# A change to a kernel

A Trainium2 kernel in raw Bass. Each change is traced through the code before it is run; then its result is given, and at the end why.

## The inputs

The reference program's inputs, by name, type and shape:

~~~text
x: float32 [8, 100, 2048]
ctx_4096: float32 [8, 722, 2048]
g_xattn: float32 [1]
g_ffn: float32 [1]
L0_ffn_qweight: int32 [2048, 1536]
L0_ffn_weight_scale: float32 [2048, 1]
L0_ffn_weight_zero_point: float32 [2048, 1]
L0_ffn_bias: float32 [2048]
~~~

## The kernel

This version passes the check below. Parts that the changes do not touch are left out, as marked.

~~~python
from contextlib import ExitStack
import concourse.bass as bass
from concourse import mybir
F32 = mybir.dt.float32
F32R = mybir.dt.float32r
F16 = mybir.dt.float16
I32 = mybir.dt.int32
U16 = mybir.dt.uint16
ALU = mybir.AluOpType
ACT = mybir.ActivationFunctionType
AX = mybir.AxisListType
EPS = 1e-5
X_SCALE = 256.0
BIAS16 = 1024 + 32
def flamingo_block(nc, x, ctx_in, g_xattn, g_ffn, qweight, wscale, wzero, wbias, out):
    B, R, D = x.shape
    K = ctx_in.shape[1]
    N, WP = qweight.shape
    P = 128
    CH = D // P
    GW = K // 2
    assert K % 2 == 0 and GW <= 512 and R <= P
    ROWS = [P, P, GW - 2 * P] * 2
    FIRST = [0, P, 2 * P, GW, GW + P, GW + 2 * P]
    NT = len(ROWS)
    NCH = D // 512
    G4 = D // 4
    LAST = B - 1
    RING = 5
    AHEAD = 3
    MW = GW + GW % 2
    NB = N // 512
    MT = -(-B * R // P)
    MROWS = [min(P, B * R - m * P) for m in range(MT)]
    RT = 4
    EARLY = (LAST * R) // P
    TAIL = MROWS[-1]
    STRIPS = P // 32
    assert TAIL <= 32 and CH % STRIPS == 0 and EARLY == MT - 2
    with ExitStack() as stack:
        def sb(name, shape, dt=F32):
            return stack.enter_context(nc.sbuf_tensor(name, shape, dt))
        def psum(name, shape):
            return stack.enter_context(nc.psum_tensor(name, shape, F32))
# ... lines 45 to 55 stand in the diff
        xa = sb("xa", [P, D])
        xres = sb("xres", [P, D])
        rows = sb("rows", [P, D])
        E = sb("E", [P, 2, GW])
        pT = sb("pT", [P, NT, R])
        ident = sb("ident", [P, P])
        ident16 = sb("ident16", [P, P], F16)
        fold = sb("fold", [P, 32])
        stats = sb("stats", [P, 2, NCH, 6])
        mr = sb("mr", [P, 2, 2])
        ln = sb("ln", [P, 2, 4])
        half = sb("half", [P, 1])
        soft = sb("soft", [P, 2, 4])
        cent = sb("cent", [P, 2])
        rsum = sb("rsum", [P, 2])
        rs_all = sb("rs_all", [P, MT])
        gates = sb("gates", [P, 2])
        tg = sb("tg", [P, 3])
        def region(par, t, n=1):
            return raw[:, par, t:t + n, :].rearrange("p t d -> p (t d)")
        wraw = [region(0, k)[:, 0:WP].bitcast(I32) for k in range(2)]
        unp = [region(0, 2)[:, k * 1024:(k + 1) * 1024].bitcast(U16).rearrange("p (j g) -> p j g", j=4) for k in range(2)]
        WT = [region(0, 3, 2).bitcast(F16).rearrange("p (c n) -> p c n", c=CH),
# ... lines 79 to 87 stand in the diff
        pv = [psum(f"pv{n}", [P, 512]) for n in range(NCH)]
        T = [psum(f"T{k}", [P, 512]) for k in range(2)] + pv[0:2]
        ACC = [S[:, 0, :], S[:, 1, :]] + [b[:, :] for b in pv]
        NA = len(ACC)
        s_raw = [[sem(f"s_raw{p}{t}") for t in range(NT)] for p in range(2)]
        s_xa0 = sem("s_xa0")
        s_xa = sem("s_xa")
        s_xres = sem("s_xres")
        s_gate = sem("s_gate")
        s_x1out = sem("s_x1out")
# ... lines 98 to 103 stand in the diff
        s_id0 = sem("s_id0")
        s_id = sem("s_id")
        s_half = sem("s_half")
        s_tanh = sem("s_tanh")
        s_turned = [sem(f"s_turned{k}") for k in range(4)]
        s_free = [sem(f"s_free{k}") for k in range(4)]
# ... lines 110 to 117 left out
        s_pvt = sem("s_pvt")
        s_pv = sem("s_pv")
# ... lines 120 to 126 left out
        s_q = sem("s_q")
        s_mid = sem("s_mid")
        s_rows = sem("s_rows")
        s_rs = sem("s_rs")
        s_hi = sem("s_hi")
        s_u1 = sem("s_u1")
        s_u = sem("s_u")
        s_tg = sem("s_tg")
        s_k = sem("s_k")
        s_consts = sem("s_consts")
# ... lines 137 to 139 left out
        s_wn = sem("s_wn")
        s_wt = [sem(f"s_wt{k}") for k in range(RT)]
        s_y = sem("s_y")
        s_acc = sem("s_acc")
        s_e1 = sem("s_e1")
        s_e2 = sem("s_e2")
        s_mul = sem("s_mul")
# ... lines 147 to 154 stand in the diff
        fill("q", 0, 4)
        fill("S", 0, 2 * CH)
        fill("q", 1, 4)
# ... lines 158 to 181 stand in the diff
            def load_ctx(b, t):
                sp.dma_start(raw[0:ROWS[t], b % 2, t, :], ctx_in[b, FIRST[t]:FIRST[t] + ROWS[t], :]).then_inc(s_raw[b % 2][t], 16)
            sp.dma_start(xa[0:R, :], x[0]).then_inc(s_xa0, 16)
            for t in range(NT):
                load_ctx(0, t)
            for k, g in enumerate((g_xattn, g_ffn)):
                sp.dma_start(gates[:, k:k + 1], g.partition_broadcast(P)).then_inc(s_gate, 16)
            for t in range(NT):
                load_ctx(1, t)
            for b in range(2, B):
                for t in range(NT):
                    if t < NT - 1:
                        sp.wait_ge(s_pvt, (b - 2) * (NT - 1) + t + 1)
# ... lines 195 to 217 stand in the diff
                if nb == 0 and m == EARLY:
                    sp.wait_ge(s_x1out, 16 * B)
# ... lines 220 to 248 stand in the diff
        @block.gpsimd
        def _(pool):
            pool.memset(ident[:, :], 0.0).then_inc(s_id0, 1)
            pool.memset(ident16[:, :], 0.0).then_inc(s_id0, 1)
            pool.memset(half[:, :], -0.5).then_inc(s_half, 1)
            pool.wait_ge(s_id0, 2)
            for m in (ident, ident16):
                pool.affine_select(out=m[:, :], in_=m[:, :], compare_op=ALU.not_equal, fill=1.0,
                                   base=0, pattern=[[-1, P]], channel_multiplier=1).then_inc(s_id, 1)
            pool.memset(fold[:, :], 0.0).then_inc(s_fold, 1)
            for k in range(STRIPS):
                pool.wait_ge(s_fold, k + 1)
                pool.affine_select(out=fold[:, :], in_=fold[:, :], compare_op=ALU.not_equal, fill=1.0,
# ... lines 262 to 264 left out
            def rstd(k, b):
# ... lines 266 to 270 left out
                pool.tensor_scalar(vt, mr[0:R, k, 1:2], EPS, None, ALU.add).then_inc(s_var, 1)
                pool.wait_ge(s_var, q + 1)
                pool.tensor_tensor(y0, vt, half[0:R, :], ALU.pow).then_inc(s_pow, 1)
                pool.wait_ge(s_pow, q + 1)
                pool.tensor_tensor(a, y0, y0, ALU.mult).then_inc(s_nt, 1)
                pool.wait_ge(s_nt, q * 3 + 1)
                pool.tensor_tensor(a, a, vt, ALU.mult).then_inc(s_nt, 1)
                pool.wait_ge(s_nt, q * 3 + 2)
                pool.tensor_scalar(c, a, -0.5 * to, 1.5 * to, ALU.mult, ALU.add).then_inc(s_nt, 1)
                pool.wait_ge(s_nt, q * 3 + 3)
                pool.tensor_tensor(mr[0:R, k, 1:2], y0, c, ALU.mult).then_inc(s_rstd[k], 1)
            def next_x(b):
                f = bank("q", b - 1, 3)
                pool.wait_ge(s_turned[f[0]], f[1] + 1)
                pool.dma_start(xa[0:R, :], x[b]).then_inc(s_xa, 16)
            def x1_out(i):
                pool.wait_ge(s_x1, i * NCH + NCH)
                pool.dma_start(x1_dram[i], xres[0:R, :]).then_inc(s_x1out, 16)
# ... lines 289 to 294 stand in the diff
                pool.dma_start(xres[0:R, :], x[i]).then_inc(s_xres, 16)
            rstd(0, 0)
            pool.dma_start(xres[0:R, :], x[0]).then_inc(s_xres, 16)
            next_x(1)
            rstd(0, 1)
            for i in range(B):
                if i + 2 < B:
                    next_x(i + 2)
                if i >= 1:
                    x1_out(i - 1)
                    rstd(1, i - 1)
# ... lines 306 to 315 stand in the diff
            def copied(kind, i, f, dst, src, **how):
                k, u = bank(kind, i, f)
                act.wait_ge(s_turned[k], u + 1)
                act.activation(dst, src(T[k]), ACT.Copy, **how).then_inc(s_free[k], 1)
            def queries(b):
                for f in range(4):
                    k, u = bank("q", b, f)
                    act.wait_ge(s_turned[k], u + 1)
                    act.activation(qT[:, 0, 4 * f:4 * f + 4, :], T[k][:, 0:4 * R].rearrange("p (c r) -> p c r", r=R),
                                   ACT.Copy).then_inc(s_qhi, 1)
            def context(b):
                for f in range(2 * CH):
                    k, u = bank("S", b, f)
                    act.wait_ge(s_turned[k], u + 1)
                    act.activation(khi[:, (b * 2 * CH + f) % RING, 0:GW], T[k][:, 0:GW], ACT.Copy).then_inc(s_khi, 1)
            def exps(b):
                if b >= 1:
                    k, u = bank("P", b - 1, 1)
                    act.wait_ge(s_turned[k], u + 1)
                act.wait_ge(s_nmax, b + 1)
                act.activation(E[0:R, :, :], S[0:R, :, 0:GW], ACT.Exp, bias=soft[0:R, b % 2, 0:1],
                               accum_out=soft[0:R, b % 2, 1:2]).then_inc(s_exp, 1)
            def probs(b):
                for f in range(2):
                    k, u = bank("P", b, f)
# ... lines 341 to 352 stand in the diff
                    copied("W", n, f, WT[nb % 2][:, 8 * f:8 * f + 8, rt * P:(rt + 1) * P],
# ... lines 354 to 369 stand in the diff
                    act.wait_ge(s_y, nb * MT)
                act.wait_ge(s_strips, nb + 1)
                act.activation(parts, ACC[(nb * MT + MT - 1) % NA][:, :], ACT.Copy).then_inc(s_parts, 1)
            queries(0)
            context(0)
            act.wait_ge(s_gate, 32)
            act.activation(tg[:, 0:2], gates[:, :], ACT.Tanh).then_inc(s_tanh, 1)
            exps(0)
            queries(1)
# ... lines 379 to 403 stand in the diff
                        weights_dma(n)
        @block.vector
        def _(dve):
            def row_stats(k, b, src):
                for c in range(NCH):
                    dve.bn_stats(stats[0:R, k, c, :], src[0:R, c * 512:(c + 1) * 512]).then_inc(s_stat[k], 1)
                dve.wait_ge(s_stat[k], b * NCH + NCH)
                dve.bn_aggr(mr[0:R, k, :], stats[0:R, k, :, :].rearrange("p a b -> p (a b)")).then_inc(s_aggr[k], 1)
            def ln1_stats(b):
# ... lines 413 to 416 left out
                row_stats(0, b, xa)
            def ln1_norm(b):
                dve.wait_ge(s_rstd[0], b + 1)
                dve.tensor_scalar(xa[0:R, :], xa[0:R, :], mr[0:R, 0, 0:1], mr[0:R, 0, 1:2], ALU.subtract,
                                  ALU.mult).then_inc(s_q, 1)
# ... lines 422 to 424 left out
            def coef(b):
# ... lines 426 to 430 left out
                dve.tensor_scalar(soft[0:R, b % 2, 3:4], soft[0:R, b % 2, 2:3], tg[0:R, 0:1], None, ALU.mult).then_inc(s_coef, 1)
            def residual(i):
                dve.wait_ge(s_xres, 16 * i + 16)
                dve.wait_ge(s_coef, i + 1)
                for n in range(NCH):
                    dve.wait_ge(s_pv, i * NCH + n + 1)
                    piece = xres[0:R, n * 512:(n + 1) * 512]
                    dve.scalar_tensor_tensor(out=piece, in0=pv[n][0:R, :], scalar=soft[0:R, i % 2, 3:4], in1=piece,
                                             op0=ALU.mult, op1=ALU.add).then_inc(s_x1, 1)
            def ln2_stats(i):
                dve.wait_ge(s_x1, i * NCH + NCH)
# ... lines 442 to 449 stand in the diff
            def ln2_scale(i):
                dve.wait_ge(s_mid, i + 1)
                dve.wait_ge(s_rstd[1], i + 1)
# ... lines 453 to 474 stand in the diff
                for j, w in ((0, 0), (2, 1), (3, 2)):
# ... lines 476 to 490 stand in the diff
                if j == 0:
                    dve.wait_ge(s_consts, 2)
                    dve.wait_ge(s_rsin[0], 16)
                if nb == 0 and m == EARLY:
                    dve.wait_ge(s_rsin[1], 16 * (MT - EARLY))
                dve.wait_ge(s_x1t[j % 4], 16 * (j // 4) + 16)
                dve.scalar_tensor_tensor(out=t[0:r, :], in0=cB[0:r, cols], scalar=rs_all[0:r, m:m + 1], in1=t[0:r, :],
                                         op0=ALU.mult, op1=ALU.add).then_inc(s_e1, 1)
                dve.wait_ge(s_e1, j + 1)
                dve.tensor_tensor(t[0:r, :], t[0:r, :], bB[0:r, cols], ALU.add).then_inc(s_e2, 1)
            def after(j):
                nb, m = divmod(j, MT)
                r, cols, o = MROWS[m], slice(nb * 512, (nb + 1) * 512), ot[j % 4]
                if j >= 4:
                    dve.wait_ge(s_out[j % 4], 16 * (j // 4))
                dve.wait_ge(s_y, j + 1)
                dve.tensor_tensor(o[0:r, :], ACC[j % NA][0:r, :], scB[0:r, cols], ALU.mult).then_inc(s_mul, 1)
                dve.wait_ge(s_mul, j + 1)
                dve.wait_ge(s_e2, j + 1)
                dve.tensor_tensor(o[0:r, :], o[0:r, :], x1t[j % 4][0:r, :], ALU.add).then_inc(s_o, 1)
            def queries_lo(b):
                for f in range(4):
                    k, u = bank("q", b, f)
                    dve.wait_ge(s_qhi, 4 * b + f + 1)
                    dve.tensor_tensor(qT[:, 1, 4 * f:4 * f + 4, :], T[k][:, 0:4 * R].rearrange("p (c r) -> p c r", r=R),
                                      qT[:, 0, 4 * f:4 * f + 4, :].bitcast(F32), ALU.subtract).then_inc(s_free[k], 1)
            def context_lo(b, between):
                for f in range(2 * CH):
                    if f in between:
                        between[f]()
                    k, u = bank("S", b, f)
                    slot = (b * 2 * CH + f) % RING
                    dve.wait_ge(s_khi, b * 2 * CH + f + 1)
                    dve.tensor_tensor(klo[:, slot, 0:GW], T[k][:, 0:GW], khi[:, slot, 0:GW].bitcast(F32),
                                      ALU.subtract).then_inc(s_free[k], 1)
# ... lines 526 to 529 left out
            queries_lo(0)
# ... lines 531 to 533 left out
            dve.tensor_scalar(tg[:, 2:3], tg[:, 1:2], 1.0 / X_SCALE, None, ALU.mult).then_inc(s_tg, 1)
            dve.wait_ge(s_tg, 1)
            queries_lo(1)
            for i in range(B):
                if i >= 1:
                    residual(i - 1)
                if i < LAST:
                    context_lo(i + 1, {})
                    row_max(i + 1)
                if i >= 1:
                    ln2_stats(i - 1)
                    ln2_center(i - 1)
                if i + 2 < B:
# ... lines 547 to 584 stand in the diff
            def turn(kind, i, f, blocks):
                k, u = bank(kind, i, f)
                if u >= 1:
                    pe.wait_ge(s_free[k], u)
                for dst, src, n in blocks:
                    last = pe.transpose(dst(T[k]), src, ident[0:n, 0:n])
                last.then_inc(s_turned[k], 1)
            def written(kind, i, f):
                k, u = bank(kind, i, f)
# ... lines 594 to 602 stand in the diff
                    if f < 2 * CH:
                        g, c = divmod(f, CH)
                        if c == 0:
                            for t in range(3):
                                pe.wait_ge(s_raw[b % 2][3 * g + t], 16 * (b // 2) + 16)
                        if b >= 2 and f in (2, 3):
                            pe.wait_ge(s_x1, (b - 2) * NCH + f - 1)
                        turn("S", b, f, [(lambda s, t=t: s[:, t * P:t * P + ROWS[t]],
                                          raw[0:ROWS[t], b % 2, 3 * g + t, c * P:(c + 1) * P], ROWS[t]) for t in range(3)])
                    if f >= AHEAD:
                        e = f - AHEAD
                        g, c = divmod(e, CH)
                        slot = (b * 2 * CH + e) % RING
                        if e == 0:
                            if b >= 1:
                                pe.wait_ge(s_exp, b)
                            for d in range(2, 4):
                                written("q", b, d)
                        pe.wait_ge(s_khi, b * 2 * CH + e + 1)
                        for h in range(2):
                            pe.matmul(S[0:R, g, 0:MW], qT[:, h, c, :], khi[:, slot, :], start=(c == 0 and h == 0), stop=False)
                        written("S", b, e)
                        last = pe.matmul(S[0:R, g, 0:MW], qT[:, 0, c, :], klo[:, slot, :], start=False, stop=(c == CH - 1))
                last.then_inc(s_scores, 1)
            def probs(b):
                pe.wait_ge(s_exp, b + 1)
# ... lines 629 to 639 stand in the diff
                        last = pe.matmul(pv[n][0:R, :], pT[0:ROWS[t], t, :], raw[0:ROWS[t], b % 2, t, n * 512:(n + 1) * 512],
                                         start=(t == 0), stop=(t == NT - 1))
                        if t == NT - 1:
# ... lines 643 to 653 stand in the diff
                    k, u = bank("W", n, f)
                    pe.wait_ge(s_free[k], u)
                    for c in range(8 * f, 8 * f + 8):
                        q, gb = divmod(c, G4 // P)
# ... lines 658 to 677 stand in the diff
                    pe.wait_ge(s_x1, LAST * NCH + j - 1)
# ... lines 679 to 698 stand in the diff
            def add_strips(nb):
                j = nb * MT + MT - 1
                pe.wait_ge(s_parts, nb + 1)
                pe.matmul(ACC[j % NA][0:TAIL, :], fold[:, 0:TAIL], parts, start=True, stop=True).then_inc(s_y, 1)
            pe.wait_ge(s_id, 2)
            pe.wait_ge(s_fold, 1 + STRIPS)
            pe.wait_ge(s_pad, 2)
# ... lines 706 to 729 stand in the diff
                        multiply(nb, m)
                    else:
                        add_strips(nb)
_INS = ["x", "ctx_4096", "g_xattn", "g_ffn", "L0_ffn_qweight", "L0_ffn_weight_scale", "L0_ffn_weight_zero_point", "L0_ffn_bias"]
def kernel(**inputs):
# ... lines 735 to 739 left out
    for name in _INS:
        a = np.ascontiguousarray(inputs[name])
        arrays[f"in_{name}"] = a
        args.append(nc.dram_tensor(f"in_{name}", a.shape, mybir.dt.from_np(a.dtype), kind="ExternalInput").ap())
    shape = np.asarray(inputs["x"]).shape
    args.append(nc.dram_tensor("out_y", shape, F32, kind="ExternalOutput").ap())
# ... lines 746 to 748 left out
~~~

## The check

Each version is built for the chip and then run in the instruction-level simulator with its race detector on. The run must end, and the outputs must be finite and agree with the reference within bounds. A version can fail by a data race, a semaphore race, a deadlock, NaN or inf, wrong values, a read of memory that it has not written, or a refusal by the build. The simulator fills memory that was never written with NaN and refuses most reads of bytes that still belong to an earlier tile.

## Change 1, to the kernel above

~~~diff
--- before.py
+++ after.py
@@ -45,11 +45,13 @@
         def sem(name):
             return stack.enter_context(nc.semaphore(name))
         x1_dram = nc.dram_tensor("x1_scratch", (B, R, D), F32, kind="Internal").ap()
+        rows_dram = nc.dram_tensor("rows_scratch", (B * R, D), F32, kind="Internal").ap()
         rs_dram = nc.dram_tensor("rs_scratch", (B * R, 1), F32, kind="Internal").ap()
         x1_rows = x1_dram.rearrange("b r d -> (b r) d")
         out_rows = out.rearrange("b r n -> (b r) n")
         raw = sb("raw", [P, 2, NT, D])
-        xT = sb("xT", [P, 2, CH, B * R], F16)
+        extra = sb("extra", [P, 6, D])
+        xT_tail = sb("xT_tail", [P, 2, CH, 32], F16)
         qT = sb("qT", [P, 2, CH, R], F32R)
         khi = sb("khi", [P, RING, MW], F32R)
         klo = sb("klo", [P, RING, MW], F32R)
@@ -79,9 +81,10 @@
               region(1, 2, 2).bitcast(F16).rearrange("p (c n) -> p c n", c=CH)]
         wn = [xa[:, k * 1024:(k + 1) * 1024].bitcast(F16) for k in range(2)]
         parts = E[:, :, :].rearrange("p g k -> p (g k)")[:, 0:512]
-        scB = region(0, 5)
-        bB = region(1, 0)
-        cB = region(1, 1)
+        scB, bB, cB = (extra[:, 2 + k, :] for k in range(3))
+        xrow = [xa, extra[:, 5, :]]
+        xT = [b.bitcast(F16).rearrange("p (h c r) -> p h c r", h=2, c=CH)
+              for b in (extra[:, 0, :], extra[:, 1, :], region(0, 5), region(1, 0), region(1, 1), xres[:, :])] + [xT_tail]
         x1t = [region(1, 4)[:, k * 512:(k + 1) * 512] for k in range(4)]
         ot = [region(1, 5)[:, k * 512:(k + 1) * 512] for k in range(4)]
         S = psum("S", [P, 2, 512])
@@ -98,6 +101,8 @@
         s_rsout = sem("s_rsout")
         s_rsin = [sem(f"s_rsin{k}") for k in range(2)]
         s_w = [sem(f"s_w{k}") for k in range(2)]
+        s_rowsout = sem("s_rowsout")
+        s_xrow = [sem(f"s_xrow{k}") for k in range(2)]
         s_scB, s_bB, s_cB = sem("s_scB"), sem("s_bB"), sem("s_cB")
         s_x1t = [sem(f"s_x1t{k}") for k in range(4)]
         s_out = [sem(f"s_out{k}") for k in range(4)]
@@ -147,8 +152,8 @@
         s_o = sem("s_o")
         FILL = {}
         fills = [0] * len(T)
-        def fill(kind, i, n):
-            for f in range(n):
+        def fill(kind, i, n, first=0):
+            for f in range(first, first + n):
                 k = f % 4 if kind == "S" else f % 2
                 FILL[kind, i, f] = k, fills[k]
                 fills[k] += 1
@@ -158,24 +163,31 @@
         for i in range(B):
             if i < LAST:
                 fill("S", i + 1, 2 * CH)
-            else:
-                fill("W", 0, 2)
-                fill("W", 1, 2)
             fill("P", i, 2)
-            if i == LAST:
-                fill("W", 2, 2)
-                fill("W", 3, 2)
-            if i >= 1:
-                fill("x", i - 1, 4)
             if i + 2 < B:
                 fill("q", i + 2, 4)
-        fill("x", LAST, 4)
+            elif i < LAST:
+                fill("x", 0, 4)
+                fill("x", 1, 4)
+                fill("W", 0, 2)
+        fill("W", 1, 2)
+        fill("x", 2, 4)
+        for n in range(2, RT + 1):
+            fill("W", n, 2)
+        fill("x", 3, 4)
+        fill("x", 4, 2)
+        fill("W", RT + 1, 2)
+        fill("x", 4, 2, 2)
+        fill("W", RT + 2, 2)
+        fill("x", 5, 4)
+        fill("x", 6, 1)
+        fill("W", RT + 3, 2)
         def bank(kind, i, f):
             return FILL[kind, i, f]
         def w_tiles_after(nb, m):
-            if nb == 0:
-                return [RT + 2 + m] if RT + 2 + m < 2 * RT else []
-            return [(nb + 1) * RT + m] if nb + 1 < NB and m < RT else []
+            return [(nb + 1) * RT + m] if nb >= 1 and nb + 1 < NB and m < RT else []
+        def batches_for(m):
+            return -(-min(B * R, (m + 1) * P) // R)
         block = stack.enter_context(nc.Block())
         @block.sync
         def _(sp):
@@ -195,23 +207,23 @@
                     else:
                         sp.wait_ge(s_pv, (b - 2) * NCH + NCH)
                     load_ctx(b, t)
+                if b == 3:
+                    sp.dma_start(scB, wscale.rearrange("n o -> (n o)").partition_broadcast(P)).then_inc(s_scB, 16)
+                    sp.dma_start(bB, wbias.partition_broadcast(P)).then_inc(s_bB, 16)
+                    sp.dma_start(cB, wzero.rearrange("n o -> (n o)").partition_broadcast(P)).then_inc(s_cB, 16)
             def load_w(n):
+                if n >= 2:
+                    sp.wait_ge(s_u, n - 1)
                 sp.dma_start(wraw[n % 2], qweight[n * P:(n + 1) * P, :]).then_inc(s_w[n % 2], 16)
-            for n in range(2):
-                sp.wait_ge(s_pvt, (LAST - 1) * (NT - 1) + n + 1)
-                load_w(n)
-            for n in range(2, RT):
-                sp.wait_ge(s_u, n - 1)
-                load_w(n)
-            sp.wait_ge(s_pv, (LAST - 1) * NCH + NCH)
-            sp.dma_start(scB[:, :], wscale.rearrange("n o -> (n o)").partition_broadcast(P)).then_inc(s_scB, 16)
-            sp.wait_ge(s_pvt, LAST * (NT - 1) + 1)
-            sp.dma_start(bB[:, :], wbias.partition_broadcast(P)).then_inc(s_bB, 16)
-            sp.wait_ge(s_pvt, LAST * (NT - 1) + 2)
-            sp.dma_start(cB[:, :], wzero.rearrange("n o -> (n o)").partition_broadcast(P)).then_inc(s_cB, 16)
-            for n in range(RT, RT + 4):
-                sp.wait_ge(s_u, n - 1)
-                load_w(n)
+            def load_rows(m):
+                if m == 0:
+                    k, u = bank("q", LAST, 3)
+                    sp.wait_ge(s_turned[k], u + 1)
+                elif m >= 2:
+                    k, u = bank("x", m - 2, 3)
+                    sp.wait_ge(s_turned[k], u + 1)
+                sp.wait_ge(s_rowsout, 16 * batches_for(m))
+                sp.dma_start(xrow[m % 2][0:MROWS[m], :], rows_dram[m * P:m * P + MROWS[m], :]).then_inc(s_xrow[m % 2], 16)
             def load_x1(j):
                 nb, m = divmod(j, MT)
                 r = MROWS[m]
@@ -220,29 +232,45 @@
                 if j >= 4:
                     sp.wait_ge(s_o, j - 3)
                 sp.dma_start(x1t[j % 4][0:r, :], x1_rows[m * P:m * P + r, nb * 512:(nb + 1) * 512]).then_inc(s_x1t[j % 4], 16)
-            sp.wait_ge(s_pv, B * NCH)
+            load_rows(0)
+            load_rows(1)
+            for n in range(2):
+                sp.wait_ge(s_pvt, (LAST - 1) * (NT - 1) + n + 1)
+                load_w(n)
+            load_rows(2)
+            load_w(2)
+            load_w(3)
+            load_rows(3)
+            load_w(RT)
+            load_w(RT + 1)
+            load_rows(4)
+            load_w(RT + 2)
             sp.wait_ge(s_rsout, 16 * LAST)
             sp.dma_start(rs_all[:, 0:EARLY], rs_dram[0:EARLY * P, :].rearrange("(m p) o -> p (m o)", p=P),
                          allow_slow_non_contiguous=True).then_inc(s_rsin[0], 16)
+            sp.wait_ge(s_pv, B * NCH)
             sp.wait_ge(s_x1out, 16 * LAST)
             for j in range(4):
                 load_x1(j)
+            load_w(RT + 3)
+            load_rows(5)
+            load_rows(6)
+            sp.wait_ge(s_rsout, 16 * B)
+            for k in range(EARLY, MT):
+                sp.dma_start(rs_all[0:MROWS[k], k:k + 1], rs_dram[k * P:k * P + MROWS[k], :],
+                             allow_slow_non_contiguous=True).then_inc(s_rsin[1], 16)
             for nb in range(NB):
                 for m in range(MT):
                     j = nb * MT + m
                     r = MROWS[m]
-                    if nb == 0 and m == 1:
-                        sp.wait_ge(s_rsout, 16 * B)
-                        for k in range(EARLY, MT):
-                            sp.dma_start(rs_all[0:MROWS[k], k:k + 1], rs_dram[k * P:k * P + MROWS[k], :],
-                                         allow_slow_non_contiguous=True).then_inc(s_rsin[1], 16)
                     sp.wait_ge(s_o, j + 1)
                     sp.dma_start(out_rows[m * P:m * P + r, nb * 512:(nb + 1) * 512], ot[j % 4][0:r, :]).then_inc(s_out[j % 4], 16)
                     if j + 4 < NB * MT:
                         load_x1(j + 4)
+                    if nb == 0 and m in (4, 6):
+                        load_w(2 * RT + (m - 4) // 2)
                     for n in w_tiles_after(nb, m):
                         if n + 2 < NB * RT:
-                            sp.wait_ge(s_u, n + 1)
                             load_w(n + 2)
             for k in range(4):
                 sp.wait_ge(s_out[k], 16 * len(range(k, NB * MT, 4)))
@@ -289,6 +317,9 @@
             def rs_out(i):
                 pool.wait_ge(s_rs, i + 1)
                 pool.dma_start(rs_dram[i * R:(i + 1) * R, :], rsum[0:R, i % 2:i % 2 + 1]).then_inc(s_rsout, 16)
+            def rows_out(i):
+                pool.wait_ge(s_rows, i + 1)
+                pool.dma_start(rows_dram[i * R:(i + 1) * R, :], rows[0:R, :]).then_inc(s_rowsout, 16)
             def next_xres(i):
                 pool.wait_ge(s_x1out, 16 * i)
                 pool.wait_ge(s_mid, i)
@@ -306,10 +337,12 @@
                 if i + 2 < B:
                     rstd(0, i + 2)
                 if i >= 1:
+                    next_xres(i)
+                    rows_out(i - 1)
                     rs_out(i - 1)
-                    next_xres(i)
             x1_out(LAST)
             rstd(1, LAST)
+            rows_out(LAST)
             rs_out(LAST)
         @block.scalar
         def _(act):
@@ -341,12 +374,19 @@
                     act.wait_ge(s_turned[k], u + 1)
                     act.activation(pT[:, 3 * f:3 * f + 2, :], T[k][:, 0:2 * R].rearrange("p (t r) -> p t r", r=R), ACT.Copy)
                     act.activation(pT[0:ROWS[2], 3 * f + 2, :], T[k][0:ROWS[2], 2 * R:3 * R], ACT.Copy).then_inc(s_free[k], 1)
-            def rows_hi(b):
-                for f in range(4):
-                    k, u = bank("x", b, f)
+            def rows_hi(m, half):
+                if m == 5:
+                    act.wait_ge(s_x1out, 16 * B)
+                r = MROWS[m]
+                for f in (2 * half, 2 * half + 1):
+                    k, u = bank("x", m, f)
                     act.wait_ge(s_turned[k], u + 1)
-                    act.activation(xT[:, 0, 4 * f:4 * f + 4, b * R:(b + 1) * R],
-                                   T[k][:, 0:4 * R].rearrange("p (c r) -> p c r", r=R), ACT.Copy).then_inc(s_hi, 1)
+                    act.activation(xT[m][:, 0, 4 * f:4 * f + 4, :], T[k][:, :].rearrange("p (c r) -> p c r", r=r),
+                                   ACT.Copy).then_inc(s_hi, 1)
+            def tail_hi():
+                k, u = bank("x", MT - 1, 0)
+                act.wait_ge(s_turned[k], u + 1)
+                act.activation(xT[MT - 1][:, 0, :, :], T[k][:, :].rearrange("p (c r) -> p c r", r=TAIL), ACT.Copy).then_inc(s_hi, 1)
             def weights(n):
                 nb, rt = divmod(n, RT)
                 for f in range(2):
@@ -354,16 +394,13 @@
                            lambda t: t[:, :].bitcast(F16).rearrange("p (c n) -> p c n", n=P), bias=-float(BIAS16))
             def weights_dma(n):
                 nb, rt = divmod(n, RT)
-                if n >= RT + 2:
-                    act.wait_ge(s_wt[(n - 2) % RT], 16 * ((n - 2) // RT))
+                if n >= 2 * RT + 2:
+                    act.wait_ge(s_wt[(n - 2) % RT], 16 * ((n - 2) // RT - 1))
                 act.wait_ge(s_u, n + 1)
                 act.activation(wn[n % 2], unp[n % 2].rearrange("p j g -> p (j g)").bitcast(F16), ACT.Copy,
                                bias=-float(BIAS16)).then_inc(s_wn, 1)
-                if n == RT:
-                    act.wait_ge(s_pvt, LAST * (NT - 1) + 4)
-                if nb >= 2:
-                    act.wait_ge(s_y, (nb - 1) * MT)
-                act.wait_ge(s_wn, n - RT + 1)
+                act.wait_ge(s_y, (nb - 1) * MT)
+                act.wait_ge(s_wn, n - 2 * RT + 1)
                 act.dma_start_transpose(WT[nb % 2][:, :, rt * P:(rt + 1) * P], wn[n % 2]).then_inc(s_wt[rt], 16)
             def strips(nb):
                 if nb >= 1:
@@ -379,25 +416,33 @@
             for i in range(B):
                 if i < LAST:
                     context(i + 1)
-                else:
-                    weights(0)
-                    weights(1)
-                probs(i)
-                if i < LAST:
+                    probs(i)
                     exps(i + 1)
-                else:
-                    weights(2)
-                    weights(3)
-                if i >= 1:
-                    rows_hi(i - 1)
                 if i + 2 < B:
                     queries(i + 2)
-            weights_dma(RT)
-            weights_dma(RT + 1)
-            for nb in range(NB):
+            for m in range(2):
+                for h in range(2):
+                    rows_hi(m, h)
+            weights(0)
+            probs(LAST)
+            weights(1)
+            for h in range(2):
+                rows_hi(2, h)
+            for n in range(2, RT + 1):
+                weights(n)
+            for h in range(2):
+                rows_hi(3, h)
+            rows_hi(4, 0)
+            weights(RT + 1)
+            rows_hi(4, 1)
+            weights(RT + 2)
+            for h in range(2):
+                rows_hi(5, h)
+            tail_hi()
+            strips(0)
+            weights(RT + 3)
+            for nb in range(1, NB):
                 for m in range(MT):
-                    if nb == 0 and m == 3:
-                        rows_hi(LAST)
                     if m == MT - 2:
                         strips(nb)
                     for n in w_tiles_after(nb, m):
@@ -442,8 +487,7 @@
                 row_stats(1, i, xres)
             def ln2_center(i):
                 if i >= 1:
-                    k, u = bank("x", i - 1, 3)
-                    dve.wait_ge(s_turned[k], u + 1)
+                    dve.wait_ge(s_rowsout, 16 * i)
                 dve.wait_ge(s_aggr[1], i + 1)
                 dve.tensor_scalar(rows[0:R, :], xres[0:R, :], mr[0:R, 1, 0:1], None, ALU.subtract, ALU.add,
                                   accum_out=cent[0:R, i % 2:i % 2 + 1]).then_inc(s_mid, 1)
@@ -453,22 +497,29 @@
                 dve.tensor_scalar(rows[0:R, :], rows[0:R, :], mr[0:R, 1, 1:2], None, ALU.mult).then_inc(s_rows, 1)
                 if i >= 2:
                     dve.wait_ge(s_rsout, 16 * (i - 1))
-                dve.tensor_scalar(rsum[0:R, i % 2:i % 2 + 1], cent[0:R, i % 2:i % 2 + 1], mr[0:R, 1, 1:2], None, ALU.mult).then_inc(s_rs, 1)
-            def rows_lo(b):
-                for f in range(4):
-                    k, u = bank("x", b, f)
-                    dve.wait_ge(s_hi, 4 * b + f + 1)
-                    hi, lo = (xT[:, h, 4 * f:4 * f + 4, b * R:(b + 1) * R] for h in range(2))
-                    dve.tensor_tensor(lo, T[k][:, 0:4 * R].rearrange("p (c r) -> p c r", r=R), hi, ALU.subtract).then_inc(s_free[k], 1)
+                dve.tensor_scalar(rsum[0:R, i % 2:i % 2 + 1], cent[0:R, i % 2:i % 2 + 1], mr[0:R, 1, 1:2], -1.0, ALU.mult,
+                                  ALU.mult).then_inc(s_rs, 1)
+            def rows_lo(m, half):
+                r = MROWS[m]
+                for f in (2 * half, 2 * half + 1):
+                    k, u = bank("x", m, f)
+                    dve.wait_ge(s_hi, 4 * m + f + 1)
+                    hi, lo = (xT[m][:, h, 4 * f:4 * f + 4, :] for h in range(2))
+                    dve.tensor_tensor(lo, T[k][:, :].rearrange("p (c r) -> p c r", r=r), hi, ALU.subtract).then_inc(s_free[k], 1)
+            def tail_lo():
+                k, u = bank("x", MT - 1, 0)
+                dve.wait_ge(s_hi, 4 * (MT - 1) + 1)
+                hi, lo = (xT[MT - 1][:, h, :, :] for h in range(2))
+                dve.tensor_tensor(lo, T[k][:, :].rearrange("p (c r) -> p c r", r=TAIL), hi, ALU.subtract).then_inc(s_free[k], 1)
             def unpack(n):
                 dve.wait_ge(s_w[n % 2], 16 * (n // 2) + 16)
                 if n == 0:
                     dve.wait_ge(s_pvt, (LAST - 1) * (NT - 1) + 3)
-                if 2 <= n < RT + 2:
+                if 2 <= n < 2 * RT + 2:
                     k, u = bank("W", n - 2, 1)
                     dve.wait_ge(s_turned[k], u + 1)
-                elif n >= RT + 2:
-                    dve.wait_ge(s_wn, n - 2 - RT + 1)
+                elif n >= 2 * RT + 2:
+                    dve.wait_ge(s_wn, n - 2 - 2 * RT + 1)
                 p = wraw[n % 2].bitcast(U16).rearrange("p (g w h) -> p g w h", w=3, h=2)
                 dve.tensor_scalar(unp[n % 2][:, 1, :], p[:, :, 0, 0], 6, 63, ALU.logical_shift_right,
                                   ALU.bitwise_and).then_inc(s_u1, 1)
@@ -476,15 +527,15 @@
                     dve.tensor_scalar(unp[n % 2][:, j, :], p[:, :, w, 0], 63, 0x6400, ALU.bitwise_and, ALU.bitwise_or)
                 dve.wait_ge(s_u1, n + 1)
                 dve.tensor_scalar(unp[n % 2][:, 1, :], unp[n % 2][:, 1, :], 0x6400, None, ALU.bitwise_or).then_inc(s_u, 1)
-            def constants():
+            def scale_and_bias():
                 dve.wait_ge(s_scB, 16)
-                dve.tensor_scalar(scB[:, :], scB[:, :], tg[:, 2:3], None, ALU.mult).then_inc(s_k, 1)
+                dve.tensor_scalar(scB, scB, tg[:, 2:3], None, ALU.mult).then_inc(s_k, 1)
+                dve.wait_ge(s_bB, 16)
+                dve.tensor_scalar(bB, bB, tg[:, 1:2], None, ALU.mult).then_inc(s_consts, 1)
+            def shares():
                 dve.wait_ge(s_cB, 16)
-                dve.tensor_scalar(cB[:, :], cB[:, :], -1.0, 32.0, ALU.mult, ALU.add).then_inc(s_k, 1)
-                dve.wait_ge(s_bB, 16)
-                dve.tensor_scalar(bB[:, :], bB[:, :], tg[:, 1:2], None, ALU.mult).then_inc(s_consts, 1)
-                dve.wait_ge(s_k, 2)
-                dve.tensor_tensor(cB[:, :], cB[:, :], scB[:, :], ALU.mult).then_inc(s_consts, 1)
+                dve.wait_ge(s_k, 1)
+                dve.scalar_tensor_tensor(out=cB, in0=cB, scalar=32.0, in1=scB, op0=ALU.subtract, op1=ALU.mult).then_inc(s_consts, 1)
             def before(j):
                 nb, m = divmod(j, MT)
                 r, cols, t = MROWS[m], slice(nb * 512, (nb + 1) * 512), x1t[j % 4]
@@ -547,38 +598,57 @@
                     ln1_stats(i + 2)
                 if i < LAST:
                     coef(i + 1)
-                else:
-                    unpack(2)
-                if i >= 1:
-                    ln2_scale(i - 1)
+                    if i >= 1:
+                        ln2_scale(i - 1)
                 if i + 2 < B:
                     ln1_norm(i + 2)
-                if i == LAST - 1:
+                    queries_lo(i + 2)
+                elif i < LAST:
+                    rows_lo(0, 0)
+                    rows_lo(0, 1)
+                    scale_and_bias()
                     unpack(0)
+                    rows_lo(1, 0)
                     unpack(1)
-                if i == LAST:
-                    unpack(3)
-                if i >= 1:
-                    rows_lo(i - 1)
-                if i + 2 < B:
-                    queries_lo(i + 2)
+                    rows_lo(1, 1)
+            unpack(2)
+            rows_lo(2, 0)
+            ln2_scale(LAST - 1)
+            rows_lo(2, 1)
+            unpack(3)
+            shares()
             unpack(RT)
-            unpack(RT + 1)
             residual(LAST)
             ln2_stats(LAST)
             ln2_center(LAST)
-            constants()
             ln2_scale(LAST)
+            rows_lo(3, 0)
+            rows_lo(3, 1)
+            unpack(RT + 1)
             before(0)
-            for nb in range(NB):
+            rows_lo(4, 0)
+            before(1)
+            after(0)
+            rows_lo(4, 1)
+            unpack(RT + 2)
+            before(2)
+            after(1)
+            before(3)
+            after(2)
+            unpack(RT + 3)
+            rows_lo(5, 0)
+            rows_lo(5, 1)
+            tail_lo()
+            for j in range(3, MT):
+                before(j + 1)
+                after(j)
+            for nb in range(1, NB):
                 for m in range(MT):
                     j = nb * MT + m
                     for n in w_tiles_after(nb, m):
                         unpack(n)
                     if j + 1 < NB * MT:
                         before(j + 1)
-                    if nb == 0 and m == 2:
-                        rows_lo(LAST)
                     after(j)
         @block.tensor
         def _(pe):
@@ -594,9 +664,10 @@
                 pe.wait_ge(s_free[k], u + 1)
             def at(j, width, r=P):
                 return lambda t: t[0:r, j * width:(j + 1) * width]
-            def queries(b):
-                pe.wait_ge(s_q, b + 1)
-                for f in range(4):
+            def queries(b, fills=range(4)):
+                if 0 in fills:
+                    pe.wait_ge(s_q, b + 1)
+                for f in fills:
                     turn("q", b, f, [(at(j, R), xa[0:R, (4 * f + j) * P:(4 * f + j + 1) * P], R) for j in range(4)])
             def scores(b):
                 for f in range(2 * CH + AHEAD):
@@ -629,11 +700,11 @@
                 for f in range(2):
                     turn("P", b, f, [(at(t, R, ROWS[t]), E[0:R, f, t * P:t * P + ROWS[t]], R) for t in range(3)])
             def attend(b, between={}):
-                for f in range(2):
-                    written("P", b, f)
                 for t in range(NT):
                     if t in between:
                         between[t]()
+                    if t % 3 == 0:
+                        written("P", b, t // 3)
                     for n in range(NCH):
                         if t == 0 and b >= 1:
                             pe.wait_ge(s_x1, (b - 1) * NCH + n + 1)
@@ -643,11 +714,14 @@
                             last.then_inc(s_pv, 1)
                     if t < NT - 1:
                         last.then_inc(s_pvt, 1)
-            def normed(b):
-                pe.wait_ge(s_rows, b + 1)
-                for f in range(4):
-                    turn("x", b, f, [(at(j, R), rows[0:R, 4 * gb * P + q:4 * (gb + 1) * P:4], R)
-                                     for j in range(4) for q, gb in [divmod(4 * f + j, G4 // P)]])
+            def normed(m, fills):
+                r = MROWS[m]
+                if 0 in fills:
+                    pe.wait_ge(s_xrow[m % 2], 16 * (m // 2) + 16)
+                for f in fills:
+                    n = 512 // r
+                    turn("x", m, f, [(at(j, r), xrow[m % 2][0:r, 4 * gb * P + q:4 * (gb + 1) * P:4], r)
+                                     for j in range(n) for q, gb in [divmod(n * f + j, G4 // P)]])
             def weights(n):
                 pe.wait_ge(s_u, n + 1)
                 for f in range(2):
@@ -658,20 +732,19 @@
                         last = pe.transpose(T[k][:, :].bitcast(F16)[:, (c % 8) * P:(c % 8 + 1) * P],
                                             unp[n % 2][:, q, gb * P:(gb + 1) * P].bitcast(F16), ident16[:, :])
                     last.then_inc(s_turned[k], 1)
-            def multiply(nb, m):
+            def multiply(nb, m, between={}):
                 j = nb * MT + m
                 r = MROWS[m]
                 if m == 0:
-                    if nb == 0:
-                        for f in range(2):
-                            written("W", RT - 1, f)
-                    else:
+                    for f in range(2):
+                        if nb < 2:
+                            written("W", nb * RT + RT - 1, f)
+                    if nb >= 2:
                         for k in range(RT):
-                            pe.wait_ge(s_wt[k], 16 * nb)
-                if nb == 0 and m in (0, EARLY - 1):
-                    b = {0: LAST - 2, EARLY - 1: LAST - 1}[m]
+                            pe.wait_ge(s_wt[k], 16 * (nb - 1))
+                if nb == 0:
                     for f in (2, 3):
-                        written("x", b, f)
+                        written("x", m, f)
                 if j < 2:
                     pe.wait_ge(s_exp, B)
                 elif j < NA:
@@ -679,20 +752,21 @@
                 else:
                     pe.wait_ge(s_mul, j - NA + 1)
                 for c in range(CH):
+                    if c in between:
+                        between[c]()
                     for h in range(2):
-                        last = pe.matmul(ACC[j % NA][0:r, :], xT[:, h, c, m * P:m * P + r], WT[nb % 2][:, c, :],
+                        last = pe.matmul(ACC[j % NA][0:r, :], xT[m][:, h, c, :], WT[nb % 2][:, c, :],
                                          start=(c == 0 and h == 0), stop=(c == CH - 1 and h == 1))
                 last.then_inc(s_y, 1)
             def multiply_tail(nb):
                 j = nb * MT + MT - 1
                 if nb == 0:
-                    for f in (2, 3):
-                        written("x", LAST, f)
+                    written("x", MT - 1, 0)
                 pe.wait_ge(s_mul, j - NA + 1)
                 for c in range(0, CH, STRIPS):
                     for h in range(2):
                         for k in range(STRIPS):
-                            last = pe.matmul(ACC[j % NA][32 * k:32 * k + TAIL, :], xT[:, h, c + k, (MT - 1) * P:(MT - 1) * P + TAIL],
+                            last = pe.matmul(ACC[j % NA][32 * k:32 * k + TAIL, :], xT[MT - 1][:, h, c + k, :],
                                              WT[nb % 2][:, c + k, :], start=(c == 0 and h == 0),
                                              stop=(c == CH - STRIPS and h == 1), tile_position=(0, 32 * k))
                 last.then_inc(s_strips, 1)
@@ -706,24 +780,27 @@
             queries(0)
             scores(0)
             queries(1)
-            for i in range(B):
-                if i < LAST:
-                    scores(i + 1)
+            for i in range(LAST):
+                scores(i + 1)
+                probs(i)
+                if i + 2 < B:
+                    attend(i, {4: lambda: queries(i + 2, (0, 1)), 5: lambda: queries(i + 2, (2, 3))})
                 else:
-                    weights(0)
-                    weights(1)
-                probs(i)
-                if i == 0:
-                    attend(i, {5: lambda: queries(2)})
-                elif i + 2 < B:
-                    attend(i, {4: lambda: normed(i - 1), 5: lambda: queries(i + 2)})
-                elif i < LAST:
-                    attend(i, {4: lambda: normed(i - 1)})
-            attend(LAST, {3: lambda: weights(2), 4: lambda: weights(3), 5: lambda: normed(LAST - 1)})
-            for nb in range(NB):
+                    attend(i, {1: lambda: normed(0, (0, 1)), 2: lambda: normed(0, (2, 3)),
+                               3: lambda: normed(1, (0, 1)), 4: lambda: normed(1, (2, 3)), 5: lambda: weights(0)})
+            probs(LAST)
+            attend(LAST, {1: lambda: weights(1), 2: lambda: normed(2, (0, 1)), 3: lambda: normed(2, (2, 3)),
+                          4: lambda: weights(2), 5: lambda: weights(3)})
+            multiply(0, 0, {8: lambda: weights(RT)})
+            multiply(0, 1, {5: lambda: normed(3, (0, 1)), 11: lambda: normed(3, (2, 3))})
+            multiply(0, 2, {3: lambda: normed(4, (0, 1)), 7: lambda: weights(RT + 1), 11: lambda: normed(4, (2, 3))})
+            multiply(0, 3, {8: lambda: weights(RT + 2)})
+            multiply(0, 4, {3: lambda: normed(5, (0, 1)), 8: lambda: normed(5, (2, 3)), 13: lambda: normed(6, (0,))})
+            multiply_tail(0)
+            multiply(0, 5, {8: lambda: weights(RT + 3)})
+            add_strips(0)
+            for nb in range(1, NB):
                 for m in range(MT):
-                    if nb == 0 and m == 3:
-                        normed(LAST)
                     if m == MT - 2:
                         multiply_tail(nb)
                     if m < MT - 1:
~~~

### Trace

**Step 1. Hunks in order.**
- Buffers: adds `rows_dram`, `extra` and `xT_tail`; removes the large `xT`.
- Views: `scB/bB/cB` become extra 2..4. `xrow` is `xa` or extra 5. `xT[0..6]` are extra 0, extra 1, region(0,5), region(1,0), region(1,1), `xres` and `xT_tail`.
- Semaphores: `s_rowsout`, `s_xrow[2]`.
- FILL table: x fills now go per 128-row tile, W per tile, with a new order.
- SP: `load_rows`, `load_w` with its own wait, early constants.
- Pool: `rows_out`.
- ACT: `rows_hi(m, half)`, `tail_hi`, new order, `weights_dma` from n=8.
- DVE: `s_rowsout` guards `rows`, `rsum` is negated, constants are split, new order.
- PE: split `queries`, later `written("P")`, `normed(m, fills)`, `multiply` with `between`.

**Step 2. Shapes and space.** Seven `xT` views, a TAIL of 32 and EARLY = MT-2 = 5 fit B=8, R=100, D=2048: 800 rows, MROWS six 128s and 32. Old `xT` took 2·16·800·2 = 51200 B per partition. New: 6·2048·4 = 49152 plus 2·16·32·2 = 2048, also 51200. Growth is zero. Each view but `xT_tail` holds 2·16·128 fp16 = 8192 B, one 2048-float row. `T` as "(c r)" gives c=4 for r=128 and c=16 for r=32, matching `n = 512 // r`.

**Step 3. Does FILL match PE order?** PE: i=6 attend gives x0, x1, W0; probs gives P7; attend(7) gives W1, x2, W2, W3. Then come W4, x3, x4(0,1), W5, x4(2,3), W6, x5, x6, W7. The table lists exactly that. ACT runs the same order, with `strips(0)` only between tail and W7, and PE issues `multiply_tail(0)` before W7. Each fill waits `s_free[k] >= u`, so increments from ACT and DVE on one semaphore are serial.

**Step 4. Does the moved `written("P")` expose pT?** t=0 waits for P fill 0 and t=3 for fill 1. pT columns 3..5 are first read at t=3. Closed by `if t % 3 == 0: written("P", b, t // 3)`.

**Step 5. `rows` and `rows_dram`.** `ln2_center(i)` waits `s_rowsout >= 16*i`, so the DMA of batch i-1 has fully landed before the overwrite. `rows_out(i)` needs `s_rows`, which follows that center, so only one DMA on the semaphore is in flight. Tiles need batches 2, 3, 4, 6, 7, 8, 8 from `batches_for`; tile 4 ends at row 639 and batch 6 at 699. Reads are covered.

**Step 6. `xrow` reuse.** `load_rows(0)` overwrites `xa` after the q fill (7,3) turned, the last reader. Tiles 2..6 wait for x(m-2,3). `s_xrow` counts 16, 32, 48, 64 are serial. `wn` reuses `xa` from n=8, after ACT's `tail_hi` waited for x6 turned.

**Step 7. Aliased xT regions.** region(0,5) holds batch 6 t=5; x2 is turned in attend(7), after it. region(1,0) and (1,1) hold batch 7; x3 and x4 are turned after attend(7). WT[0], region(0,3,2), is written after W0 turned at t=5 of attend(6), past the t=3 and t=4 reads. WT[1] follows W4, turned in multiply(0,0). PE matmuls complete in program order, as the Trainium skill's TensorE page says, so a turned increment covers these reads.

**Step 8. Can `xT[5]` overwrite live `xres`?** Readers of the last batch are the stats, center and the x1 DMA. `act.wait_ge(s_x1out, 16 * B)` closes the DMA. x5 needs `s_rowsout` 128, which needs `s_rows` 8, after `s_mid` 8. That covers the DVE reads. No later `next_xres` exists.

**Step 9. Deadlock, attend(6).** x0 at t=1 needs `load_rows(0)`: q7 turned in attend(5), rowsout 32. x0 f2 needs `rows_lo(0,0)`, behind coef(7) and exps(7); exps(7) waits only for P(6,1) turned and the row max. `unpack(0)` waits `s_pvt` 33 (t=2 done) and sits before `rows_lo(1,0)`, which PE needs only at t=4. `load_w(0)` and `load_w(1)` want pvt 31 and 32. It proceeds.

**Step 10. Deadlock, attend(7).** W1 needs s_u 2, done. `load_w(2)` follows `load_rows(2)` (x0 turned, rowsout 64). x2 f2 needs `rows_lo(2,0)`, which follows `unpack(2)` (W0 turned). `ln2_scale(6)` waits for rstd only. `unpack(3)` needs W1; `unpack(4)` needs W2 turned at t=4 and `load_w(4)`, behind `load_rows(3)` with rowsout 96, done in iteration 6. `residual(7)` comes after `unpack(4)`, and PE needs s_u 5 only in multiply(0,0).

**Step 11. Deadlock, nb=0.** SP: `load_rows(4)` rowsout 112 follows scale(6). `load_w(6)` s_u 5, rs_all, x1 loads, `load_w(7)` s_u 6: `unpack(5)` stands before `before(0)`. W5 in multiply(0,2) waits for `rows_lo(4,0)`, which stands behind before(0) and needs x4(0,1) turned. W6 needs s_u 7: `unpack(6)` follows after(0) and `rows_lo(4,1)`, both fed by earlier PE work. x5 wants rowsout 128, from scale(7). x6 waits for x5 f2's free. before(4) needs `load_x1(4)`, after SP passes `load_rows(6)` (x4 turned) and s_o 1. before(5) gets rsin[1] 32. No cycle.

**Step 12. Accumulators.** j=0,1 wait `s_exp` 8; j=2..5 wait `s_x1` 29..32; j=6 waits `s_mul` 1. x and W fills use T[0], T[1] only, not the ACC banks. So transposes inside an accumulation group clear `has_written` bits of other banks, never of the open group.

**Step 13. Weight pipeline from n=8.** `load_w(8)` and `load_w(9)` wait s_u 7 and 8. `unpack(8)` and `unpack(9)` wait for W6 and W7. `unpack(10)` waits s_wn 1. `weights_dma(10)` waits s_wt[0] 16. nb=2 waits `s_wt` 16, nb=1 `written("W",7,f)`. WT[0] rewrite waits `s_y` 7, WT[1] rewrite 14. Counts agree.

**Step 14. Values.** Old term: rs·(32-z)·s. New: (-rs)·(z-32)·s, equal. `shares` waits `s_k` 1 for scB and `before(0)` waits `s_consts` 2. `tg[:, 2:3]` is waited on through `s_tg`. Tail lhsT is 32 wide. x1t loads wait `s_pv` 32 before touching region(1,4). `rs_all` columns 5 and 6 wait rsout 128.

**Step 15. Weighing.** Riskiest is `xT[5]` over `xres`, closed by `act.wait_ge(s_x1out, 16 * B)` together with the rowsout chain. Next is the long cross-engine order at nb=0, which traced without a cycle. The omitted lines decide nothing found here. The forecast is a pass.

Verdict before the run: it passes the check (chance of passing: 84 in 100).

### Result

The version failed with a semaphore race.

~~~text
SemaphoreRace: Pool (I-619) increments semaphore 117:s_rsout from 112 to 128 and is not ordered after SP (I-171)'s wait for it >= 112, which can be met by Pool (I-601) (incremented it to 112) and also by this update: on hardware the wait may pass after either.
~~~

## Trying a fix

The message sets Pool's increment of `s_rsout` from 112 to 128 against SP's wait for 112. In the code these are `rs_out(LAST)` and `sp.wait_ge(s_rsout, 16 * LAST)`, with batch 6's DMA supplying 112. `ln2_scale(7)` waits only for `16 * (i - 1)`, 96. The old order issued `next_xres(7)` behind `rs_out(6)`, and `residual(7)` waited for that load, which likely gave the order. The change puts `next_xres(i)` before `rs_out(i - 1)`. Earlier batches still have Pool's later wait on `s_x1out`; the last has none. SP may not yet have waited, so neither ordering holds. A repair must order each increment behind its predecessor. A wait inside `rs_out` does so for every batch and keeps the new order; `rows_out` already has it through `ln2_center`.

~~~diff
--- before.py
+++ after.py
@@ -317,4 +317,6 @@
             def rs_out(i):
                 pool.wait_ge(s_rs, i + 1)
+                if i >= 1:
+                    pool.wait_ge(s_rsout, 16 * i)
                 pool.dma_start(rs_dram[i * R:(i + 1) * R, :], rsum[0:R, i % 2:i % 2 + 1]).then_inc(s_rsout, 16)
             def rows_out(i):
~~~

Pool now issues batch 7's DMA only after `s_rsout` reached 112, so the increment to 128 follows all that SP's wait counts. The DVE waits gain the same order. The new wait needs only a DMA that Pool issued earlier, so it adds no cycle, and its counts run 16 to 112. What remains is a second race or a stall in the long tile order, hidden by this first message; the other DMA counters traced as serial. Chance of passing: 84 in 100.

The patched version passed the check.

The run confirms that the patched version passes, though it was not run on a chip. The patch cures the fault and keeps the new DMA order. Only `rs_out(LAST)` lacked an order; for batches 1 to 6 Pool's `s_x1out` wait already gave it, so the DVE waits gained nothing there. The last DMA gives up a possible overlap with its predecessor. A wait for the last batch alone would be the narrower mend. Nor must a repair order each increment behind its predecessor: an increment ordered after SP's wait would be safe as well. The trace had called only `s_rowsout` and `s_xrow` serial, not all the other DMA counters.

## Why change 1 failed

A wait on a count is safe when the uncounted increment follows the wait or follows the counted increments. The Trainium skill's DMA page gives the chip's reason: each engine posts its own +1, so a later DMA's early increments can fill a count. SP could then read rows 600 to 639, which belong to batch 6, before that batch's sums have landed there (not run).

The trace in hindsight. Step 5 asked whether two DMAs could be in flight on `s_rowsout`. No step asked it of `s_rsout`; step 11 only named the `rs_all` load, and step 14 only used the value 128. Step 1 listed "`rows_out`" for Pool and missed the swap. Step 10's statement that `ln2_scale(6)` waits for rstd only is false: it also waits for `s_mid` and for `s_rsout >= 80`. Neither wait stalled the patched run, but the second is on the semaphore that no step checked.

In the new order the DMAs issued after `rs_out(6)` are `x1_out(LAST)` and `rows_out(LAST)`, and neither is waited for before `rs_out(LAST)`. Earlier batches are covered by the DMA page's strongly ordered increments: `next_xres(i)`, which stands before `rs_out(i - 1)`, waits for `s_x1out` of a DMA issued after `rs_out(i - 2)`. Step 15's pass therefore rested on an unchecked semaphore; the patched version supplies the missing wait in `rs_out` itself.

To carry over. When a change moves DMAs or the waits between them, check every semaphore that several DMAs share: each increment that a wait does not count must be ordered after that wait, or after the increments that it counts. Include the last trip, where a later DMA's waited completion may have been the only proof.
